# Group-normalised channel attention with residual, over pairs of images, through Gram matrices

A Trainium2 kernel in raw Bass, and a series of changes to it. Each change is traced through the code, then its result is given.

The kernel handles 16 images as 8 pairs. Each pair is three tiles of 2304 columns in one of three `x_sb` slots, and `for_pairs` peels step -1 and the last two steps around a loop over pairs 0 to 5. SP loads and stores, DVE takes the group-norm statistics, ACT and GpSimd make fp16 high and low halves, and PE builds a Gram matrix from which norms, scores and folded output weights follow. Step p finishes pair p, builds the Gram matrix of pair p + 1 and takes the statistics of pair p + 2. PSUM is held as two banks each for `g_ps`, `s_ps`, `t_ps` and `o_ps`, and many phases reuse the same bank. All ordering between engines is by hand-counted semaphores such as `x_in`, `bn_done`, `nrm_mm`, `ml_ok` and `out_ok`.

## The inputs

The reference program's inputs, by name, type and shape:

~~~text
x: float32 [16, 192, 48, 48]
L0_conv_w_qkv: float32 [192, 576]
L0_conv_temperature: float32 [1, 8, 1, 1]
L0_conv_w_out: float32 [192, 192]
L0_conv_b_out: float32 [192]
~~~

## The kernel

This version passes the check below.

~~~python
from contextlib import ExitStack
import numpy as np
import concourse.bass as bass
from concourse import mybir
ALU = mybir.AluOpType
ACT = mybir.ActivationFunctionType
F32 = mybir.dt.float32
F16 = mybir.dt.float16
BF16 = mybir.dt.bfloat16
AX_X = mybir.AxisListType.X
P = 128
HEADS = 8
CG = 6
GN_EPS = 1e-5
NORM_EPS = 1e-12
NX = 3
TOK_RING = 3
GN_COL = 400
X_SCALE = 1 / 8
M_SCALE = 8.0
W_SCALE = 16.0
A_SCALE = 16.0
NORM_FACTOR = W_SCALE * X_SCALE ** 2
LOGIT_FACTOR = NORM_FACTOR / (W_SCALE ** 2 * X_SCALE ** 2)
M_EVAC = M_SCALE / (W_SCALE ** 2 * A_SCALE)
G_C, G_HL, G_B = 192, 256, 448
def slot_is_vector(j):
    return j % 3 == 2
def preact_attention(nc, x, w_qkv, temperature, w_out, b_out, ident, groups, headmask, out):
    B, C, H, W = x.shape
    N = H * W
    D = C // HEADS
    C1 = C - P
    PAIRS = B // 2
    SLOTS = N // P
    HC = C // 2
    NH = HEADS // 2
    HALF = N // 2
    TILE = 3 * N
    BLOCKS = [(c, min(512, N - c)) for c in range(0, N, 512)]
    NB = len(BLOCKS)
    OUTS = [(t, c, w) for t in (0, 2, 1) for c, w in BLOCKS]
    NO = len(OUTS)
    NV = sum(slot_is_vector(j) for j in range(SLOTS))
    NA = SLOTS - NV
    CHUNKS = [(t, hf) for hf in (0, 1) for t in (0, 2, 1)]
    NC_ = len(CHUNKS)
    assert C == 192 and N % P == 0 and (2 * NO) % 2 == 0 and SLOTS % 6 == 0 and PAIRS % 2 == 0
    x_d = x.rearrange("b c h w -> b c (h w)")
    o_d = out.rearrange("b c h w -> b c (h w)")
    with ExitStack() as ctx:
        def sb(name, shape, dt=F32):
            return ctx.enter_context(nc.sbuf_tensor(name, shape, dt))
        def sem(name):
            return ctx.enter_context(nc.semaphore(name))
        x_sb = sb("x_sb", [P, NX * TILE])
        h_sb = sb("h_sb", [P, 2, 3, N], F16)
        l_sb = sb("l_sb", [P, 2, 3, N], F16)
        xn = sb("xn", [P, 2, HALF])
        tok = sb("tok", [P, TOK_RING, 2, 384], F16)
        w0 = sb("w0", [P, 3 * C])
        w1 = sb("w1", [P, 3 * C])
        wh0 = sb("wh0", [P, 2 * C], F16)
        wl0 = sb("wl0", [P, 2 * C], F16)
        wh1 = sb("wh1", [P, 2 * C], F16)
        wl1 = sb("wl1", [P, 2 * C], F16)
        wkh1 = sb("wkh1", [P, 2, C], F16)
        wkl1 = sb("wkl1", [P, 2, C], F16)
        wvh = sb("wvh", [HC, 2, C], F16)
        wvl = sb("wvl", [HC, 2, C], F16)
        woh = sb("woh", [HC, 2, C + P], F16)
        wol = sb("wol", [HC, 2, C + P], F16)
        id16 = sb("id16", [P, P], F16)
        grp = sb("grp", [P, 6, P], BF16)
        mask = sb("mask", [HC, HC])
        mask16 = sb("mask16", [HC, HC], F16)
        id32 = sb("id32", [HC, HC])
        ones = sb("ones", [P, 3], F16)
        minus_half = sb("minus_half", [P, 1])
        bias = sb("bias", [P, 3])
        tmp2 = sb("tmp2", [HC, 2])
        temp4 = sb("temp4", [HC, 4])
        bnst = sb("bnst", [P, 3, NB * 6])
        mv = sb("mv", [P, 3, 2])
        msq = sb("msq", [P, 3])
        parts = sb("parts", [P, 3, 3, 2], BF16)
        res1 = sb("res1", [P, 3, 2])
        res2 = sb("res2", [P, 3, 2])
        gsum = sb("gsum", [P, 3, 2])
        gvar = sb("gvar", [P, 3])
        grs = sb("grs", [P, 3])
        rb = sb("rb", [P, 2, 3])
        e16 = sb("e16", [P, 2, 320], F16)
        q16 = sb("q16", [P, 2, 2, 256], F16)
        z16 = sb("z16", [P, 2, C], F16)
        tq = sb("tq", [P, 3, 2, C], F16)
        pf = sb("pf", [P, 3, 2 * C])
        ph = sb("ph", [P, 3, 2 * C], F16)
        pl = sb("pl", [P, 3, 2 * C], F16)
        n8 = sb("n8", [HC, 8])
        r8 = sb("r8", [HC, 8])
        rk = sb("rk", [HC, 4])
        dq = sb("dq", [HC, 4, HC])
        rq = sb("rq", [HC, 4, HC])
        lg = sb("lg", [HC, 4, HC])
        lz = sb("lz", [HC, 4, D])
        ez = sb("ez", [HC, 4, D])
        mx = sb("mx", [HC, 4])
        sm = sb("sm", [HC, 4])
        a16 = sb("a16", [HC, 2, 4, D], F16)
        ax = sb("ax", [HC, 2, 4, NH, D], F16)
        vh = sb("vh", [HC, 2, 2 * C], F16)
        vl = sb("vl", [HC, 2, 2 * C], F16)
        mh0 = sb("mh0", [P, 2, C], F16)
        ml0 = sb("ml0", [P, 2, C], F16)
        mh1 = sb("mh1", [P, 3, P], F16)
        ml1 = sb("ml1", [P, 3, P], F16)
        st = xn[:, :, :].rearrange("p a n -> p (a n)")
        st_grp = st[:, 0:6 * P]
        st_id = st[:, 768:896]
        st_wo = st[0:HC, 896:896 + 2 * C].rearrange("p (j c) -> p j c", j=2)
        g_ps = ctx.enter_context(nc.psum_tensor("g_ps", [P, 2, 512], F32))
        s_ps = ctx.enter_context(nc.psum_tensor("s_ps", [P, 2, 512], F32))
        t_ps = ctx.enter_context(nc.psum_tensor("t_ps", [P, 2, 1024], F16))
        o_ps = ctx.enter_context(nc.psum_tensor("o_ps", [P, 2, 512], F32))
        z_ps = s_ps[:, 1, 0:C].bitcast(F16)
        c_in = sem("c_in")
        set_v = sem("set_v")
        fills = sem("fills")
        wv_tr = sem("wv_tr")
        x_in = [[sem(f"x_in{t}_{m}") for m in (0, 1)] for t in range(3)]
        stored = [sem(f"stored{t}") for t in range(3)]
        bn_done = sem("bn_done")
        aggr = sem("aggr")
        stat = sem("stat")
        gn_mm = sem("gn_mm")
        gstep = sem("gstep")
        norm = sem("norm")
        h_ok = sem("h_ok")
        xn_ok = sem("xn_ok")
        l_ok = sem("l_ok")
        tr_mm = sem("tr_mm")
        tok_a = sem("tok_a")
        tok_v = sem("tok_v")
        gram_mm = sem("gram_mm")
        e_ok = sem("e_ok")
        gfull = sem("gfull")
        gh_ok = sem("gh_ok")
        gl_ok = sem("gl_ok")
        z_mm = sem("z_mm")
        z_ok = sem("z_ok")
        t_mm = sem("t_mm")
        th_ok = sem("th_ok")
        tl_ok = sem("tl_ok")
        pf_ok = sem("pf_ok")
        ph_ok = sem("ph_ok")
        pl_ok = sem("pl_ok")
        nrm_mm = sem("nrm_mm")
        s_mm = sem("s_mm")
        n8_ok = sem("n8_ok")
        r8_ok = sem("r8_ok")
        dq_ok = sem("dq_ok")
        rk_ok = sem("rk_ok")
        rq_mm = sem("rq_mm")
        rq_ok = sem("rq_ok")
        var_ok = sem("var_ok")
        grs_ok = sem("grs_ok")
        soft = sem("soft")
        exp_ok = sem("exp_ok")
        attn_s = sem("attn_s")
        attn = sem("attn")
        v_mm = sem("v_mm")
        vh_ok = sem("vh_ok")
        vl_ok = sem("vl_ok")
        m_mm = sem("m_mm")
        mh_ok = sem("mh_ok")
        ml_ok = sem("ml_ok")
        out_mm = sem("out_mm")
        out_ok = sem("out_ok")
        STAT, GVAR, NORM, SOFT, ATTN = 6, 4, 2, 5, 5
        def need(eng, s, value):
            if not isinstance(value, int) or value > 0:
                eng.wait_ge(s, value)
        class Chain:
            def __init__(self, eng, s, base, length):
                self.eng, self.s, self.base, self.length, self.n = eng, s, base, length, 0
            def then(self, ins):
                ins.then_inc(self.s, 1)
                self.n += 1
                assert self.n <= self.length
                if self.n < self.length:
                    self.eng.wait_ge(self.s, self.base + self.n)
        def xcol(q, t, c, n):
            return x_sb[:, bass.ds((q % NX) * TILE + t * N + c, n)]
        def for_pairs(eng, step):
            step(-1)
            with eng.Fori(0, PAIRS // 2 - 1, 1) as i:
                for off in (0, 1):
                    step(2 * i + off, off, i)
            step(PAIRS - 2)
            step(PAIRS - 1)
        block = ctx.enter_context(nc.Block())
        @block.sync
        def _(sp):
            def fixed(v):
                return v if isinstance(v, int) else sp.snap(v)
            def ends(q):
                at, image = [fixed((q % NX) * TILE + t * N) for t in range(3)], [fixed(2 * q + b) for b in (0, 1)]
                def tile(dram, t):
                    rows = [(slice(0, P), slice(0, P), t // 2)] if t != 1 else \
                        [(slice(C1 * b, C1 * b + C1), slice(P, C), b) for b in (0, 1)]
                    return [(x_sb[part, bass.ds(at[t], N)],
                             dram[bass.ds(image[b], 1), chan, :].rearrange("o c n -> (o c) n")) for part, chan, b in rows]
                return tile
            def load(tile, par, t):
                for chip, dram in tile(x_d, t):
                    sp.dma_start(chip, dram).then_inc(x_in[t][par], 16)
            def store(tile, t):
                for chip, dram in tile(o_d, t):
                    sp.dma_start(dram, chip).then_inc(stored[t], 16)
            def step(p, par=None, half=None):
                if isinstance(p, int) and p < 0:
                    for q in (0, 1):
                        for t in (0, 2, 1):
                            load(ends(q), q, t)
                    sp.wait_ge(bn_done, 3)
                    return
                if not isinstance(p, int) or p + 2 < PAIRS:
                    tile, before = ends(p + 2), {n: fixed(p * n) for n in (16, 32)}
                    for t in (0, 2, 1):
                        need(sp, stored[t], before[32 if t == 1 else 16])
                        load(tile, par, t)
                tile, done = ends(p), [fixed(p * NO + (k + 1) * NB) for k in range(3)]
                for k, t in enumerate((0, 2, 1)):
                    sp.wait_ge(out_ok, done[k])
                    store(tile, t)
            for_pairs(sp, step)
            for t in range(3):
                sp.wait_ge(stored[t], PAIRS * (32 if t == 1 else 16))
        @block.gpsimd
        def _(pool):
            def split(q, par, cs):
                for c in cs:
                    t, hf = CHUNKS[c]
                    pool.wait_ge(h_ok, q * NC_ + c + 1)
                    pool.wait_ge(xn_ok, q * NC_ + c + 1)
                    if c == 0:
                        need(pool, out_mm, (q - 1) * NO)
                    nc.gpsimd.tensor_tensor(l_sb[:, par, t, hf * HALF:hf * HALF + HALF], xn[:, c % 2, :],
                                            h_sb[:, par, t, hf * HALF:hf * HALF + HALF], ALU.subtract).then_inc(l_ok, 1)
            def group_power(q):
                pool.wait_ge(var_ok, q + 1)
                nc.gpsimd.tensor_tensor(grs[:, :], gvar[:, :], minus_half[:, :].to_broadcast([P, 3]), ALU.pow
                                        ).then_inc(grs_ok, 1)
            def norm_power(q):
                pool.wait_ge(n8_ok, q + 1)
                nc.gpsimd.tensor_tensor(r8[:, :], n8[:, :], minus_half[0:HC, :].to_broadcast([HC, 8]), ALU.pow
                                        ).then_inc(r8_ok, 1)
            def low_products(q):
                for k in range(3):
                    pool.wait_ge(ph_ok, 3 * q + k + 1)
                    nc.gpsimd.tensor_tensor(pl[:, k, :], pf[:, k, :], ph[:, k, :], ALU.subtract).then_inc(pl_ok, 1)
            def step(p, par=None, half=None):
                first = isinstance(p, int) and p < 0
                par = p % 2 if isinstance(p, int) else par
                if first:
                    group_power(0)
                    split(0, 0, range(NC_))
                more, norm_next = (not isinstance(p, int) or p + k < PAIRS for k in (1, 2))
                if norm_next:
                    group_power(p + 2)
                if more:
                    low_products(p + 1)
                if norm_next:
                    split(p + 2, par, range(2))
                if more:
                    norm_power(p + 1)
                if norm_next:
                    split(p + 2, par, range(2, NC_))
            pool.wait_ge(fills, 1)
            for_pairs(pool, step)
        @block.scalar
        def _(act):
            act.dma_start(st_grp, groups).then_inc(c_in, 16)
            act.dma_start(st_id, ident).then_inc(c_in, 16)
            act.dma_start(w0[:, :], w_qkv[0:P, :]).then_inc(c_in, 16)
            act.dma_start(w1[0:C1, :], w_qkv[P:C, :]).then_inc(c_in, 16)
            act.dma_start(w1[C1:P, :], w_qkv[P:C, :]).then_inc(c_in, 16)
            act.dma_start(mask[:, :], headmask).then_inc(c_in, 16)
            act.dma_start(st_wo, w_out.rearrange("(j p) c -> p j c", j=2)).then_inc(c_in, 16)
            with nc.allow_non_contiguous_dma(reason="biases and temperatures, once"):
                act.dma_start(bias[:, 0:1], b_out[0:P].rearrange("(p o) -> p o", o=1)).then_inc(c_in, 16)
                act.dma_start(bias[0:C1, 1:2], b_out[P:C].rearrange("(p o) -> p o", o=1)).then_inc(c_in, 16)
                act.dma_start(bias[C1:P, 1:2], b_out[P:C].rearrange("(p o) -> p o", o=1)).then_inc(c_in, 16)
                t_d = temperature.rearrange("a (j g) b c -> (a b c g) j", j=2)
                for g in range(NH):
                    act.dma_start(tmp2[g * D:g * D + D, :], t_d[g:g + 1, :].to_broadcast([D, 2])).then_inc(c_in, 16)
            def split(q, par, cs):
                for c in cs:
                    t, hf = CHUNKS[c]
                    if c == 0:
                        act.wait_ge(norm, (q + 1) * NORM)
                        need(act, out_mm, (q - 1) * NO)
                        if isinstance(q, int) and q == 0:
                            act.wait_ge(set_v, 2)
                    need(act, l_ok, q * NC_ + c - 1)
                    src = xcol(q, t, hf * HALF, HALF)
                    nc.scalar.activation(xn[:, c % 2, :], src, ACT.Identity,
                                         bias=rb[:, 1, t:t + 1], scale=rb[:, 0, t:t + 1]).then_inc(xn_ok, 1)
                    nc.scalar.activation(h_sb[:, par, t, hf * HALF:hf * HALF + HALF], src, ACT.Identity,
                                         bias=rb[:, 1, t:t + 1], scale=rb[:, 0, t:t + 1]).then_inc(h_ok, 1)
            def to_tok(q, j):
                act.wait_ge(tr_mm, q * SLOTS + j + 1)
                need(act, gram_mm, q * SLOTS + j + 1 - TOK_RING)
                nc.scalar.copy(tok[:, j % TOK_RING, :, :].rearrange("p b n -> p (b n)"), t_ps[:, j % 2, 0:768]
                               ).then_inc(tok_a, 1)
            def spread_norms(q):
                act.wait_ge(rq_mm, q + 1)
                nc.scalar.copy(rq[:, :, :].rearrange("p a c -> p (a c)"), s_ps[0:HC, 0, 0:4 * HC]).then_inc(rq_ok, 1)
            def exp(q):
                act.wait_ge(soft, (q + 1) * SOFT)
                nc.scalar.activation(ez[:, :, :], lz[:, :, :], ACT.Exp).then_inc(exp_ok, 1)
            def high_v(q):
                for b in (0, 1):
                    act.wait_ge(v_mm, 2 * q + b + 1)
                    nc.scalar.copy(vh[:, b, :], s_ps[0:HC, b, 0:2 * C]).then_inc(vh_ok, 1)
            def high_m(q):
                act.wait_ge(fills, 1)
                act.wait_ge(m_mm, 2 * q + 1)
                need(act, out_mm, q * NO)
                nc.scalar.mul(mh0[:, :, :].rearrange("p b c -> p (b c)"), s_ps[:, 0, 0:2 * C], M_EVAC).then_inc(mh_ok, 1)
                act.wait_ge(m_mm, 2 * q + 2)
                m1 = mh1[:, :, :].rearrange("p t c -> p (t c)")
                nc.scalar.mul(m1[0:C1, 0:C], s_ps[0:C1, 1, 0:C], M_EVAC)
                nc.scalar.mul(m1[C1:P, C:2 * C], s_ps[C1:P, 1, 0:C], M_EVAC).then_inc(mh_ok, 1)
            def small_gram(q):
                act.wait_ge(gram_mm, (q + 1) * SLOTS)
                for b in (0, 1):
                    nc.scalar.copy(e16[:, b, :], g_ps[:, b, G_C:512]).then_inc(e_ok, 1)
            def high_gram(q):
                for b in (0, 1):
                    act.wait_ge(gfull, 2 * q + b + 1)
                    nc.scalar.copy(q16[:, b, 0, :], g_ps[:, b, 0:256]).then_inc(gh_ok, 1)
            def high_t(q, k):
                src = g_ps[:, k, :] if k < 2 else s_ps[:, 0, :]
                act.wait_ge(t_mm, 3 * q + k + 1)
                nc.scalar.copy(tq[:, k, 0, :], src[:, 0:C]).then_inc(th_ok, 1)
            def high_p(q, k):
                act.wait_ge(pf_ok, 3 * q + k + 1)
                nc.scalar.copy(ph[:, k, :], pf[:, k, :]).then_inc(ph_ok, 1)
            LATE = 2
            def step(p, par=None, half=None):
                first = isinstance(p, int) and p < 0
                loop = not isinstance(p, int)
                par = p % 2 if not loop else par
                if first:
                    split(0, 0, range(NC_))
                gram, small = loop or p + 1 < PAIRS, not first
                late = {1: NC_ - 2, 4: NC_ - 1}
                for j in range(SLOTS):
                    if gram and not slot_is_vector(j):
                        to_tok(p + 1, j)
                    if gram and not first and j in late:
                        split(p + 1, 1 - par, [late[j]])
                    if small and j == 1:
                        spread_norms(p)
                    if small and j == 5:
                        exp(p)
                    if small and j == 10:
                        high_v(p)
                    if small and j == 13:
                        high_m(p)
                if gram:
                    small_gram(p + 1)
                    high_gram(p + 1)
                    high_t(p + 1, 0)
                    for k in (1, 2):
                        high_t(p + 1, k)
                        high_p(p + 1, k - 1)
                    high_p(p + 1, 2)
                if loop or p + 2 < PAIRS:
                    split(p + 2, par, range(NC_ - LATE))
            for_pairs(act, step)
        @block.vector
        def _(dve):
            V = nc.vector
            V.memset(minus_half[:, :], -0.5)
            V.memset(ones[:, 0:1], 1.0)
            V.memset(ones[0:C1, 1:2], 1.0)
            V.memset(ones[C1:P, 1:2], 0.0)
            V.memset(ones[0:C1, 2:3], 0.0)
            V.memset(ones[C1:P, 2:3], 1.0)
            V.memset(wl1[C1:P, :], 0.0)
            for z in (wkh1, wkl1):
                V.memset(z[C1:P, 0, :], 0.0)
                V.memset(z[0:C1, 1, :], 0.0)
            V.memset(mh1[:, :, :], 0.0)
            V.memset(ml1[:, :, :], 0.0).then_inc(fills, 1)
            dve.wait_ge(c_in, 16 * (10 + NH))
            V.tensor_copy(grp[:, :, :].rearrange("p a m -> p (a m)"), st_grp)
            V.tensor_copy(id16[:, :], st_id)
            V.tensor_copy(id32[:, :], st_id[0:HC, 0:HC])
            V.tensor_copy(mask16[:, :], mask[:, :])
            V.tensor_scalar(temp4[:, 0:2], tmp2[:, :], LOGIT_FACTOR, None, ALU.mult)
            V.tensor_scalar(temp4[:, 2:4], tmp2[:, :], LOGIT_FACTOR, None, ALU.mult)
            V.tensor_copy(bias[:, 2:3], bias[:, 0:1])
            qk = slice(0, 2 * C)
            V.tensor_scalar(wh0[:, :], w0[:, qk], W_SCALE, None, ALU.mult)
            V.tensor_scalar(wh1[:, :], w1[:, qk], W_SCALE, None, ALU.mult)
            for b in (0, 1):
                V.tensor_scalar(wkh1[C1 * b:C1 * b + C1, b, :], w1[C1 * b:C1 * b + C1, C:2 * C], W_SCALE, None, ALU.mult)
            V.tensor_scalar(woh[:, :, 0:C], st_wo, W_SCALE, None, ALU.mult)
            V.tensor_scalar(woh[:, :, C:C + P], st_wo[:, :, 0:P], W_SCALE, None, ALU.mult).then_inc(set_v, 1)
            dve.wait_ge(set_v, 1)
            dve.wait_ge(fills, 1)
            def low(dst, src, hi):
                return V.scalar_tensor_tensor(out=dst, in0=src, scalar=W_SCALE, in1=hi, op0=ALU.mult, op1=ALU.subtract)
            low(wl0[:, :], w0[:, qk], wh0[:, :])
            low(wl1[0:C1, :], w1[0:C1, qk], wh1[0:C1, :])
            for b in (0, 1):
                r = slice(C1 * b, C1 * b + C1)
                low(wkl1[r, b, :], w1[r, C:2 * C], wkh1[r, b, :])
            low(wol[:, :, 0:C], st_wo, woh[:, :, 0:C])
            low(wol[:, :, C:C + P], st_wo[:, :, 0:P], woh[:, :, C:C + P]).then_inc(set_v, 1)
            dve.wait_ge(wv_tr, 1)
            wv_ps = s_ps[0:HC, 0, 0:2 * C].rearrange("p (j c) -> p j c", j=2)
            V.tensor_scalar(wvh[:, :, :], wv_ps, W_SCALE, None, ALU.mult).then_inc(set_v, 1)
            dve.wait_ge(set_v, 3)
            low(wvl[:, :, :], wv_ps, wvh[:, :, :]).then_inc(set_v, 1)
            def piece(q, par, half, k):
                t, (c, w) = (0, 2, 1)[k // NB], BLOCKS[k % NB]
                if k % NB == 0:
                    dve.wait_ge(x_in[t][par], (half + 1) * (32 if t == 1 else 16))
                ins = V.bn_stats(bnst[:, t, 6 * (k % NB):6 * (k % NB) + 6], xcol(q, t, c, w))
                if k % NB == NB - 1:
                    ins.then_inc(bn_done, 1)
            def channel_stats(q):
                dve.wait_ge(bn_done, 3 * q + 3)
                V.memset(msq[:, :], 0.0)
                for t in range(3):
                    V.bn_aggr(mv[:, t, :], bnst[:, t, :]).then_inc(aggr, 1)
                dve.wait_ge(aggr, 3 * q + 3)
                ch = Chain(dve, stat, q * STAT, STAT)
                ch.then(V.tensor_tensor(msq[:, :], mv[:, :, 0], mv[:, :, 0], ALU.mult))
                ch.then(V.tensor_tensor(mv[:, :, 1], mv[:, :, 1], msq[:, :], ALU.add))
                ch.then(V.tensor_copy(parts[:, 0, :, :], mv[:, :, :]))
                ch.then(V.tensor_tensor(res1[:, :, :], mv[:, :, :], parts[:, 0, :, :], ALU.subtract))
                ch.then(V.tensor_copy(parts[:, 1, :, :], res1[:, :, :]))
                ch.then(V.tensor_tensor(parts[:, 2, :, :], res1[:, :, :], parts[:, 1, :, :], ALU.subtract))
            def group_variance(q):
                dve.wait_ge(gn_mm, q + 1)
                ch = Chain(dve, gstep, q * GVAR, GVAR)
                ch.then(V.tensor_reduce(gsum[:, :, :],
                                        s_ps[:, 1, GN_COL:GN_COL + 18].rearrange("p (t a s) -> p t s a", t=3, a=3),
                                        AX_X, ALU.add))
                ch.then(V.tensor_scalar(gsum[:, :, :], gsum[:, :, :], 1 / CG, None, ALU.mult))
                ch.then(V.tensor_tensor(gvar[:, :], gsum[:, :, 0], gsum[:, :, 0], ALU.mult))
                ch.then(V.tensor_tensor(gvar[:, :], gsum[:, :, 1], gvar[:, :], ALU.subtract))
                dve.wait_ge(gstep, (q + 1) * GVAR)
                V.tensor_scalar(gvar[:, :], gvar[:, :], GN_EPS, GN_EPS, ALU.add, ALU.max).then_inc(var_ok, 1)
            def scale_shift(q):
                dve.wait_ge(grs_ok, q + 1)
                need(dve, h_ok, q * NC_)
                ch = Chain(dve, norm, q * NORM, NORM)
                ch.then(V.tensor_scalar(rb[:, 0, :], grs[:, :], X_SCALE, None, ALU.mult))
                ch.then(V.scalar_tensor_tensor(out=rb[:, 1, :], in0=gsum[:, :, 0], scalar=-1.0, in1=rb[:, 0, :],
                                               op0=ALU.mult, op1=ALU.mult))
            def to_tok(q, j):
                dve.wait_ge(tr_mm, q * SLOTS + j + 1)
                need(dve, gram_mm, q * SLOTS + j + 1 - TOK_RING)
                V.tensor_copy(tok[:, j % TOK_RING, :, :].rearrange("p b n -> p (b n)"), t_ps[:, j % 2, 0:768]
                              ).then_inc(tok_v, 1)
            def norms(q):
                dve.wait_ge(nrm_mm, q + 1)
                V.tensor_scalar(n8[:, :], s_ps[0:HC, 0, 0:8], NORM_EPS ** 2 * NORM_FACTOR, None, ALU.max
                                ).then_inc(n8_ok, 1)
            def diagonals(q):
                dve.wait_ge(r8_ok, q + 1)
                V.tensor_tensor(dq[:, :, :], r8[:, 4:8].unsqueeze(2).to_broadcast([HC, 4, HC]),
                                id32[:, :].unsqueeze(1).to_broadcast([HC, 4, HC]), ALU.mult).then_inc(dq_ok, 1)
                V.tensor_tensor(rk[:, :], r8[:, 0:4], temp4[:, :], ALU.mult).then_inc(rk_ok, 1)
            def softmax_in(q):
                dve.wait_ge(rq_ok, q + 1)
                dve.wait_ge(s_mm, q + 1)
                dve.wait_ge(rk_ok, q + 1)
                ch = Chain(dve, soft, q * SOFT, SOFT)
                ch.then(V.tensor_tensor(lg[:, :, :].rearrange("p a c -> p (a c)"), s_ps[0:HC, 1, 0:4 * HC],
                                        rq[:, :, :].rearrange("p a c -> p (a c)"), ALU.mult))
                ch.then(V.tensor_reduce(lz[:, :, :], lg[:, :, :].rearrange("p a (g d) -> p a d g", g=NH), AX_X, ALU.add))
                ch.then(V.tensor_tensor(lz[:, :, :], lz[:, :, :], rk[:, :].unsqueeze(2).to_broadcast([HC, 4, D]), ALU.mult))
                ch.then(V.tensor_reduce(mx[:, :], lz[:, :, :], AX_X, ALU.max))
                ch.then(V.tensor_tensor(lz[:, :, :], lz[:, :, :], mx[:, :].unsqueeze(2).to_broadcast([HC, 4, D]),
                                        ALU.subtract))
            def softmax_out(q):
                dve.wait_ge(exp_ok, q + 1)
                ch = Chain(dve, attn, q * ATTN, ATTN)
                ch.then(V.tensor_reduce(sm[:, :], ez[:, :, :], AX_X, ALU.add))
                ch.then(V.reciprocal(sm[:, :], sm[:, :]))
                ch.then(V.scalar_tensor_tensor(out=lz[:, :, :], in0=ez[:, :, :], scalar=A_SCALE,
                                               in1=sm[:, :].unsqueeze(2).to_broadcast([HC, 4, D]),
                                               op0=ALU.mult, op1=ALU.mult))
                V.tensor_copy(a16[:, 0, :, :], lz[:, :, :]).then_inc(attn_s, 1)
                dve.wait_ge(attn_s, 2 * q + 1)
                V.tensor_tensor(a16[:, 1, :, :], lz[:, :, :], a16[:, 0, :, :], ALU.subtract).then_inc(attn_s, 1)
                dve.wait_ge(attn_s, 2 * q + 2)
                m4 = mask16[:, :].rearrange("p (g d) -> p g d", g=NH)
                for i in (0, 1):
                    for a in range(4):
                        ins = V.tensor_tensor(ax[:, i, a, :, :], a16[:, i, a, :].unsqueeze(1).to_broadcast([HC, NH, D]),
                                              m4, ALU.mult)
                    ch.then(ins)
            def low_v(q):
                for b in (0, 1):
                    dve.wait_ge(vh_ok, 2 * q + b + 1)
                    V.tensor_tensor(vl[:, b, :], s_ps[0:HC, b, 0:2 * C], vh[:, b, :], ALU.subtract).then_inc(vl_ok, 1)
            def low_m(q):
                def lowm(dst, src, hi):
                    return V.scalar_tensor_tensor(out=dst, in0=src, scalar=M_EVAC, in1=hi, op0=ALU.mult, op1=ALU.subtract)
                dve.wait_ge(mh_ok, 2 * q + 1)
                need(dve, out_mm, q * NO)
                lowm(ml0[:, :, :].rearrange("p b c -> p (b c)"), s_ps[:, 0, 0:2 * C],
                     mh0[:, :, :].rearrange("p b c -> p (b c)")).then_inc(ml_ok, 1)
                dve.wait_ge(mh_ok, 2 * q + 2)
                h1, l1 = (m[:, :, :].rearrange("p t c -> p (t c)") for m in (mh1, ml1))
                lowm(l1[0:C1, 0:C], s_ps[0:C1, 1, 0:C], h1[0:C1, 0:C])
                lowm(l1[C1:P, C:2 * C], s_ps[C1:P, 1, 0:C], h1[C1:P, C:2 * C]).then_inc(ml_ok, 1)
            def low_gram(q):
                for b in (0, 1):
                    dve.wait_ge(gh_ok, 2 * q + b + 1)
                    V.tensor_tensor(q16[:, b, 1, :], g_ps[:, b, 0:256], q16[:, b, 0, :], ALU.subtract
                                    ).then_inc(gl_ok, 1)
            def z_copy(q):
                dve.wait_ge(z_mm, q + 1)
                V.tensor_copy(z16[:, :, :].rearrange("p b c -> p (b c)"), z_ps).then_inc(z_ok, 1)
            def low_t(q, k):
                src = g_ps[:, k, :] if k < 2 else s_ps[:, 0, :]
                dve.wait_ge(th_ok, 3 * q + k + 1)
                w = (w0 if k < 2 else w1)[:, qk]
                V.tensor_tensor(pf[:, k, :], src[:, 0:2 * C], w, ALU.mult).then_inc(pf_ok, 1)
                V.tensor_tensor(tq[:, k, 1, :], src[:, 0:C], tq[:, k, 0, :], ALU.subtract).then_inc(tl_ok, 1)
            def result(q, par, n):
                t, c, w = OUTS[n]
                dve.wait_ge(out_mm, q * NO + n + 1)
                xs = xcol(q, t, c, w)
                V.scalar_tensor_tensor(out=xs, in0=o_ps[:, (par + n) % 2, 0:w], scalar=bias[:, t:t + 1], in1=xs,
                                       op0=ALU.add, op1=ALU.add).then_inc(out_ok, 1)
            def step(p, par=None, half=None):
                first = isinstance(p, int) and p < 0
                loop = not isinstance(p, int)
                if not loop:
                    par, half = p % 2, p // 2
                if first:
                    for k in range(3 * NB):
                        piece(0, 0, 0, k)
                    channel_stats(0)
                    group_variance(0)
                    scale_shift(0)
                gram, small, norm_next = loop or p + 1 < PAIRS, not first, loop or p + 2 < PAIRS
                pieces = list(range(3 * NB)) if norm_next else []
                if small:
                    diagonals(p)
                for j in range(SLOTS):
                    if gram and slot_is_vector(j):
                        to_tok(p + 1, j)
                    if small and j == 2:
                        softmax_in(p)
                    if small and j == 5:
                        softmax_out(p)
                    if small and j == 11:
                        low_v(p)
                    if small and j == 14:
                        low_m(p)
                    if j >= 6 and pieces:
                        piece(p + 2, par, half + 1, pieces.pop(0))
                for n in range(NO):
                    if small:
                        result(p, par, n)
                    if gram and n == 1:
                        low_gram(p + 1)
                    if pieces:
                        piece(p + 2, par, half + 1, pieces.pop(0))
                    if gram and n == 3:
                        z_copy(p + 1)
                    if norm_next and n == 4:
                        channel_stats(p + 2)
                    if norm_next and n == 6:
                        group_variance(p + 2)
                    if norm_next and n == 7:
                        scale_shift(p + 2)
                    if gram and n == 10:
                        norms(p + 1)
                    if gram and n in (5, 7, 8):
                        low_t(p + 1, {5: 0, 7: 1, 8: 2}[n])
            for_pairs(dve, step)
        @block.tensor
        def _(pe):
            def mm(dst, lhs, rhs, start, stop=False):
                return nc.tensor.matmul(dst, lhs, rhs, start=start, stop=stop, skip_group_check=True)
            pe.wait_ge(c_in, 16 * (10 + NH))
            for j in (0, 1):
                cols = slice(2 * C + HC * j, 2 * C + HC * j + HC)
                nc.tensor.transpose(s_ps[0:HC, 0, C * j:C * j + P], w0[:, cols], st_id)
                last = nc.tensor.transpose(s_ps[0:HC, 0, C * j + P:C * j + C], w1[0:C1, cols], st_id[0:C1, 0:C1])
            last.then_inc(wv_tr, 1)
            def group_sums(q):
                pe.wait_ge(stat, (q + 1) * STAT)
                for dst, srcs in ((0, ((0, 0), (1, 4))), (1, ((1, 1), (0, 2), (2, 3))), (2, ((2, 0), (1, 5)))):
                    for k, (src, g) in enumerate(srcs):
                        last = mm(s_ps[:, 1, GN_COL + 6 * dst:GN_COL + 6 * dst + 6], grp[:, g, :],
                                  parts[:, :, src, :], k == 0, k == len(srcs) - 1)
                last.then_inc(gn_mm, 1)
            def transposes(q, par, j):
                if j < 2:
                    need(pe, tok_v, q * NV)
                    need(pe, tok_a, q * NA)
                elif slot_is_vector(j - 2):
                    pe.wait_ge(tok_v, q * NV + (j - 2) // 3 + 1)
                else:
                    pe.wait_ge(tok_a, q * NA + (j - 2) - (j - 1) // 3 + 1)
                if j == 0:
                    pe.wait_ge(h_ok, q * NC_ + 3)
                    pe.wait_ge(l_ok, q * NC_ + 3)
                if j * P == HALF:
                    pe.wait_ge(h_ok, q * NC_ + 6)
                    pe.wait_ge(l_ok, q * NC_ + 6)
                bank = t_ps[:, j % 2, 0:768].rearrange("p (b n) -> p b n", b=2)
                px = slice(P * j, P * j + P)
                for b in (0, 1):
                    nc.tensor.transpose(bank[:, b, 0:P], h_sb[:, par, 2 * b, px], id16[:, :])
                    nc.tensor.transpose(bank[:, b, 256:384], l_sb[:, par, 2 * b, px], id16[:, :])
                nc.tensor.transpose(bank[:, :, P:P + C1], h_sb[:, par, 1, px], id16[:, :])
                nc.tensor.transpose(bank[:, :, P + C1:P + 2 * C1], l_sb[:, par, 1, px], id16[:, :]).then_inc(tr_mm, 1)
            def gram(q, j):
                if slot_is_vector(j):
                    pe.wait_ge(tok_v, q * NV + j // 3 + 1)
                else:
                    pe.wait_ge(tok_a, q * NA + j - (j + 1) // 3 + 1)
                if j == 0:
                    need(pe, tl_ok, 3 * q)
                    need(pe, pf_ok, 3 * q)
                first, end = j == 0, j == SLOTS - 1
                for b in (0, 1):
                    s = tok[:, j % TOK_RING, b, :]
                    bank = g_ps[:, b, :]
                    mm(bank.rearrange("p (r c) -> p r c", r=2)[:, :, 0:C], s[:, 0:P], s[:, 0:384], first)
                    mm(bank[:, G_C:G_C + C1], s[:, P:256], s[:, P:C], False)
                    last = mm(bank[:, G_B:G_B + C1], s[:, 256:384], s[:, P:C], False)
                last.then_inc(gram_mm, 1)
            def finish_gram(q):
                for b in (0, 1):
                    pe.wait_ge(e_ok, 2 * q + b + 1)
                    bank, e = g_ps[:, b, :], e16[:, b, :]
                    mm(bank[:, 0:P], e[:, 128:256], id16[:, :], False)
                    mm(bank[:, 0:P], id16[:, :], e[:, 128:256], False)
                    mm(bank[:, P:C], id16[:, :], e[:, 64:128], False)
                    mm(bank[:, P:C], id16[:, :], e[:, 256:320], False)
                    mm(bank[0:C1, G_C:G_C + C1], e[C1:P, 0:C1], id16[C1:P, C1:P], False)
                    mm(bank[0:C1, G_C:G_C + C1], id16[C1:P, C1:P], e[C1:P, 0:C1], False, True).then_inc(gfull, 1)
            def gram_weights(q, ready):
                z = z16
                if not ready:
                    pe.wait_ge(gl_ok, 2 * q + 2)
                else:
                    pe.wait_ge(z_ok, q + 1)
                for b in (0, 1):
                    dst = g_ps[:, b, 0:2 * C]
                    hi, lo = (q16[:, b, i, 0:P] for i in (0, 1))
                    if not ready:
                        mm(dst, hi, wh0[:, :], True)
                        mm(dst, hi, wl0[:, :], False)
                        mm(dst, lo, wh0[:, :], False)
                    else:
                        mm(dst, z[:, b, 0:P], wh1[:, :], False)
                        mm(dst, z[:, b, 0:P], wl1[:, :], False, True).then_inc(t_mm, 1)
                if not ready:
                    need(pe, ml_ok, 2 * q)
                for k in (range(3, 5) if ready else range(3)):
                    for b in (0, 1):
                        dst = s_ps[C1 * b:C1 * b + C1, 0, 0:2 * C]
                        hi, lo = (q16[:, b, i, P:C] for i in (0, 1))
                        lhs, rhs = ((hi, wh0), (hi, wl0), (lo, wh0), (z[:, b, P:C], wh1), (z[:, b, P:C], wl1))[k]
                        last = mm(dst, lhs, rhs[:, :], k == 0, k == 4)
                if ready:
                    last.then_inc(t_mm, 1)
                    return
                for b in (0, 1):
                    for i in (0, 1):
                        rows = slice(C1 * i, C1 * i + C1)
                        nc.tensor.transpose(z_ps[rows, C * b:C * b + P], q16[:, b, i, P:C], id16[:, :])
                        last = nc.tensor.transpose(z_ps[rows, C * b + P:C * b + C], q16[0:C1, b, i, C:256],
                                                   id16[0:C1, 0:C1])
                last.then_inc(z_mm, 1)
            def norms_and_scores(q):
                pe.wait_ge(ph_ok, 3 * q + 3)
                pe.wait_ge(pl_ok, 3 * q + 3)
                pe.wait_ge(tl_ok, 3 * q + 3)
                for m in range(8):
                    b, j = m // 2 % 2, m % 2
                    cols = slice((C if m < 4 else 0) + HC * j, (C if m < 4 else 0) + HC * j + HC)
                    terms = [(ph[:, b, cols], 0), (pl[:, b, cols], 0), (ph[:, 2, cols], 1 + b), (pl[:, 2, cols], 1 + b)]
                    for k, (lhs, o) in enumerate(terms):
                        last = mm(s_ps[0:HC, 0, m:m + 1], lhs, ones[:, o:o + 1], k == 0, k == 3)
                last.then_inc(nrm_mm, 1)
                for b in (0, 1):
                    for j in (0, 1):
                        kc = slice(HC * j, HC * j + HC)
                        wk = slice(C + HC * j, C + HC * j + HC)
                        dst = s_ps[0:HC, 1, HC * (2 * b + j):HC * (2 * b + j) + HC]
                        terms = [(wh0[:, wk], tq[:, b, 0, kc]), (wh0[:, wk], tq[:, b, 1, kc]), (wl0[:, wk], tq[:, b, 0, kc]),
                                 (wkh1[:, b, kc], tq[:, 2, 0, kc]), (wkh1[:, b, kc], tq[:, 2, 1, kc]),
                                 (wkl1[:, b, kc], tq[:, 2, 0, kc])]
                        for k, (lhs, rhs) in enumerate(terms):
                            last = mm(dst, lhs, rhs, k == 0, k == 5)
                last.then_inc(s_mm, 1)
            def spread_norms(q):
                pe.wait_ge(dq_ok, q + 1)
                mm(s_ps[0:HC, 0, 0:4 * HC], mask[:, :], dq[:, :, :].rearrange("p a c -> p (a c)"), True, True
                   ).then_inc(rq_mm, 1)
            def attn_values(q):
                pe.wait_ge(attn, (q + 1) * ATTN)
                for b in (0, 1):
                    for j in (0, 1):
                        a_hi, a_lo = (ax[:, i, 2 * b + j, :, :].rearrange("p g d -> p (g d)") for i in (0, 1))
                        dst = s_ps[0:HC, b, C * j:C * j + C]
                        mm(dst, a_hi, wvh[:, j, :], True)
                        mm(dst, a_hi, wvl[:, j, :], False)
                        last = mm(dst, a_lo, wvh[:, j, :], False, True)
                    last.then_inc(v_mm, 1)
            def folded_weights(q):
                pe.wait_ge(vl_ok, 2 * q + 2)
                for b in (0, 1):
                    for j in (0, 1):
                        c0 = C * j
                        dst = s_ps[:, 0, C * b:C * b + C]
                        mm(dst, vh[:, b, c0:c0 + P], woh[:, j, 0:C], j == 0)
                        mm(dst, vh[:, b, c0:c0 + P], wol[:, j, 0:C], False)
                        last = mm(dst, vl[:, b, c0:c0 + P], woh[:, j, 0:C], False, j == 1)
                last.then_inc(m_mm, 1)
                for j in (0, 1):
                    for k in range(3):
                        for b in (0, 1):
                            v, wo = ((vh, woh), (vh, wol), (vl, woh))[k]
                            last = mm(s_ps[C1 * b:C1 * b + C1, 1, 0:C], v[:, b, C * j + P:C * j + C],
                                      wo[:, j, P * b:P * b + C], j == 0 and k == 0, j == 1 and k == 2)
                last.then_inc(m_mm, 1)
            def result(q, par, n):
                t, c, w = OUTS[n]
                if n == 0:
                    pe.wait_ge(ml_ok, 2 * q + 2)
                need(pe, out_ok, q * NO + (n - 1 if n >= 2 else 0))
                dst = o_ps[:, (par + n) % 2, 0:w]
                h, l = (a[:, par, :, c:c + w] for a in (h_sb, l_sb))
                if t != 1:
                    b = t // 2
                    mm(dst, mh0[:, b, 0:P], h[:, t, :], True)
                    mm(dst, mh0[:, b, 0:P], l[:, t, :], False)
                    mm(dst, mh1[:, t, :], h[:, 1, :], False)
                    mm(dst, mh1[:, t, :], l[:, 1, :], False)
                    mm(dst, ml0[:, b, 0:P], h[:, t, :], False)
                    mm(dst, ml1[:, t, :], h[:, 1, :], False, True).then_inc(out_mm, 1)
                else:
                    mm(dst, mh1[:, 1, :], h[:, 1, :], True)
                    mm(dst, mh1[:, 1, :], l[:, 1, :], False)
                    mm(dst, ml1[:, 1, :], h[:, 1, :], False)
                    for k, (m, a) in enumerate(((mh0, h), (mh0, l), (ml0, h))):
                        for b in (0, 1):
                            last = mm(dst[C1 * b:C1 * b + C1, :], m[:, b, P:C], a[:, 2 * b, :], False, k == 2)
                    last.then_inc(out_mm, 1)
            def step(p, par=None, half=None):
                first = isinstance(p, int) and p < 0
                loop = not isinstance(p, int)
                par = p % 2 if not loop else par
                if first:
                    pe.wait_ge(set_v, 4)
                    pe.wait_ge(fills, 1)
                    group_sums(0)
                more, small, norm_next = loop or p + 1 < PAIRS, not first, loop or p + 2 < PAIRS
                if more:
                    transposes(p + 1, 1 - par, 0)
                    transposes(p + 1, 1 - par, 1)
                for j in range(SLOTS):
                    if more:
                        gram(p + 1, j)
                        if j + 2 < SLOTS:
                            transposes(p + 1, 1 - par, j + 2)
                    if small and j == 0:
                        spread_norms(p)
                    if small and j == 8:
                        attn_values(p)
                    if small and j == 11:
                        folded_weights(p)
                for n in range(NO):
                    if small:
                        result(p, par, n)
                    if more and n == 0:
                        finish_gram(p + 1)
                    if more and n == 2:
                        gram_weights(p + 1, False)
                    if more and n == 4:
                        gram_weights(p + 1, True)
                    if norm_next and n == 5:
                        group_sums(p + 2)
                    if more and n == 9:
                        norms_and_scores(p + 1)
            for_pairs(pe, step)
def constants():
    C, C1 = 192, 64
    channel = [np.arange(P), P + np.arange(P) % C1, np.arange(P)]
    image = [np.zeros(P, int), np.arange(P) // C1, np.ones(P, int)]
    grp = np.zeros((P, 6, P), np.float32)
    for n, (src, dst) in enumerate(((0, 0), (1, 1), (0, 1), (2, 1), (1, 0), (1, 2))):
        grp[:, n, :] = ((channel[src] // CG)[:, None] == (channel[dst] // CG)[None]) & \
            (image[src][:, None] == image[dst][None])
    head = np.arange(C // 2) // (C // HEADS)
    return {"ident": np.eye(P, dtype=np.float32), "groups": grp.reshape(P, 6 * P),
            "headmask": (head[:, None] == head[None]).astype(np.float32)}
_INS = ['x', 'L0_conv_w_qkv', 'L0_conv_temperature', 'L0_conv_w_out', 'L0_conv_b_out']
_OUTS = [((16, 192, 48, 48), 'float32')]
def kernel(**inputs):
    import numpy as _np
    import concourse.bacc as _bacc
    from concourse import mybir as _mybir
    from concourse.bass_utils import run_bass_kernel_spmd as _run
    nc = _bacc.Bacc("TRN2", target_bir_lowering=False, num_devices=1)
    arrays, args = {}, []
    given = {name: _np.ascontiguousarray(inputs[name]) for name in _INS}
    given.update(constants())
    for name, a in given.items():
        arrays[f"in_{name}_dram"] = a
        args.append(nc.dram_tensor(f"in_{name}_dram", a.shape, _mybir.dt.from_np(a.dtype), kind="ExternalInput").ap())
    for i, (shape, dtype) in enumerate(_OUTS):
        dt = _mybir.dt.from_np(_np.dtype(dtype))
        args.append(nc.dram_tensor(f"out_{i}_dram", shape, dt, kind="ExternalOutput").ap())
    preact_attention(nc, *args)
    r = _run(nc, [arrays], core_ids=[0])
    got = tuple(r.results[0][f"out_{i}_dram"] for i in range(len(_OUTS)))
    return got[0]
~~~

## The check

Each version is built for the chip and then run in the instruction-level simulator with its race detector on. The run must end, and the outputs must be finite and agree with the reference within bounds. A version can fail by a data race (a PSUM bank conflict among them), a semaphore race, a deadlock, NaN or inf, wrong values, a read of memory that it has not written, or a refusal by the build. The simulator fills memory that was never written with NaN and refuses most reads of bytes that still belong to an earlier tile.

## Change 1, to the kernel above

~~~diff
--- before.py
+++ after.py
@@ -202,38 +202,38 @@
         block = ctx.enter_context(nc.Block())
         @block.sync
         def _(sp):
-            def fixed(v):
-                return v if isinstance(v, int) else sp.snap(v)
-            def ends(q):
-                at, image = [fixed((q % NX) * TILE + t * N) for t in range(3)], [fixed(2 * q + b) for b in (0, 1)]
-                def tile(dram, t):
-                    rows = [(slice(0, P), slice(0, P), t // 2)] if t != 1 else \
-                        [(slice(C1 * b, C1 * b + C1), slice(P, C), b) for b in (0, 1)]
-                    return [(x_sb[part, bass.ds(at[t], N)],
-                             dram[bass.ds(image[b], 1), chan, :].rearrange("o c n -> (o c) n")) for part, chan, b in rows]
-                return tile
-            def load(tile, par, t):
-                for chip, dram in tile(x_d, t):
-                    sp.dma_start(chip, dram).then_inc(x_in[t][par], 16)
-            def store(tile, t):
-                for chip, dram in tile(o_d, t):
-                    sp.dma_start(dram, chip).then_inc(stored[t], 16)
+            def load(q, par, t):
+                if t != 1:
+                    sp.dma_start(xcol(q, t, 0, N), x_d[bass.ds(2 * q + t // 2, 1), 0:P, :].rearrange("o c n -> (o c) n")
+                                 ).then_inc(x_in[t][par], 16)
+                else:
+                    for b in (0, 1):
+                        sp.dma_start(x_sb[C1 * b:C1 * b + C1, bass.ds((q % NX) * TILE + N, N)],
+                                     x_d[bass.ds(2 * q + b, 1), P:C, :].rearrange("o c n -> (o c) n")
+                                     ).then_inc(x_in[1][par], 16)
+            def store(q, t):
+                if t != 1:
+                    sp.dma_start(o_d[bass.ds(2 * q + t // 2, 1), 0:P, :].rearrange("o c n -> (o c) n"), xcol(q, t, 0, N)
+                                 ).then_inc(stored[t], 16)
+                else:
+                    for b in (0, 1):
+                        sp.dma_start(o_d[bass.ds(2 * q + b, 1), P:C, :].rearrange("o c n -> (o c) n"),
+                                     x_sb[C1 * b:C1 * b + C1, bass.ds((q % NX) * TILE + N, N)]
+                                     ).then_inc(stored[1], 16)
             def step(p, par=None, half=None):
                 if isinstance(p, int) and p < 0:
                     for q in (0, 1):
                         for t in (0, 2, 1):
-                            load(ends(q), q, t)
-                    sp.wait_ge(bn_done, 3)
+                            load(q, q, t)
                     return
                 if not isinstance(p, int) or p + 2 < PAIRS:
-                    tile, before = ends(p + 2), {n: fixed(p * n) for n in (16, 32)}
+                    sp.wait_ge(bn_done, 3 * p + 3)
                     for t in (0, 2, 1):
-                        need(sp, stored[t], before[32 if t == 1 else 16])
-                        load(tile, par, t)
-                tile, done = ends(p), [fixed(p * NO + (k + 1) * NB) for k in range(3)]
+                        need(sp, stored[t], p * (32 if t == 1 else 16))
+                        load(p + 2, par, t)
                 for k, t in enumerate((0, 2, 1)):
-                    sp.wait_ge(out_ok, done[k])
-                    store(tile, t)
+                    sp.wait_ge(out_ok, p * NO + (k + 1) * NB)
+                    store(p, t)
             for_pairs(sp, step)
             for t in range(3):
                 sp.wait_ge(stored[t], PAIRS * (32 if t == 1 else 16))
@@ -472,7 +472,7 @@
                               ).then_inc(tok_v, 1)
             def norms(q):
                 dve.wait_ge(nrm_mm, q + 1)
-                V.tensor_scalar(n8[:, :], s_ps[0:HC, 0, 0:8], NORM_EPS ** 2 * NORM_FACTOR, None, ALU.max
+                V.tensor_scalar(n8[:, :], s_ps[0:HC, 1, 384:392], NORM_EPS ** 2 * NORM_FACTOR, None, ALU.max
                                 ).then_inc(n8_ok, 1)
             def diagonals(q):
                 dve.wait_ge(r8_ok, q + 1)
@@ -699,7 +699,7 @@
                     cols = slice((C if m < 4 else 0) + HC * j, (C if m < 4 else 0) + HC * j + HC)
                     terms = [(ph[:, b, cols], 0), (pl[:, b, cols], 0), (ph[:, 2, cols], 1 + b), (pl[:, 2, cols], 1 + b)]
                     for k, (lhs, o) in enumerate(terms):
-                        last = mm(s_ps[0:HC, 0, m:m + 1], lhs, ones[:, o:o + 1], k == 0, k == 3)
+                        last = mm(s_ps[0:HC, 1, 384 + m:385 + m], lhs, ones[:, o:o + 1], k == 0, k == 3)
                 last.then_inc(nrm_mm, 1)
                 for b in (0, 1):
                     for j in (0, 1):
~~~

The sync block's load and store now compute addresses and wait values in place instead of snapping them, the bn_done wait moves into each loading step as 3 * p + 3, and the norms move to s_ps bank 1, columns 384:392. Two things are to be checked: whether norms can read bank 1 safely beside the score matmuls, and whether bn_done protects each x_in count before load raises it.

`norms_and_scores` issues 32 norm matmuls, eight columns of four terms, into `s_ps[0:HC, 1, 384 + m:385 + m]`; the last raises `nrm_mm`. The next lines on PE are 24 score matmuls into columns 0 to 383 of the same bank, partitions 0 to 95. PE's waits on `ph_ok`, `pl_ok` and `tl_ok` stand before both groups, and none stands between them. On DVE, `norms` waits only for `nrm_mm` and then reads columns 384:392 on partitions 0 to 95. `n8_ok` is awaited only by `norm_power` on GpSimd, so PE does not wait for that read before the score matmuls.

The score writes and the read therefore meet unordered in one bank. The Trainium skill's page "PSUM — Partial Sum Buffer" says that two engines collide by bank and 32-partition quadrant even at disjoint columns, and that colliding reads return wrong data.

The load side is in order. Each pair adds three to `bn_done`, so 3 * p + 3 means that `piece` has passed all its `x_in` waits for pair p before `load(p + 2, par, t)` raises those counts. The version breaks at the read in `norms`.

Verdict: it fails with a data race.

Result: the version failed with a data race.

~~~text
PsumBankConflict: PSUM bank conflict (core 0): DVE READ(s_ps) and the earlier PE WRITE(s_ps) both use PSUM bank 3, partitions 0-31, and nothing orders them: the earlier instruction is PE instruction #325 and engine DVE is only synchronized with PE instructions through #306. Two engines may not access one 2048-byte PSUM bank within the same 32-partition quadrant at the same time, reads included and whether or not their bytes overlap (here partitions 0-95 on PE and 0-95 on DVE): the bank is one single-ported RAM per partition and the hardware does not arbitrate. On trn2 the NEFF runs to completion and NRT reports TRAINIUM_NC_ERROR_TYPE_PSUM_COLLISION (NRT_EXEC_COMPLETED_WITH_ERR, code 1004), a colliding read can return corrupted data and a colliding Activation or DVE write is mostly dropped; measured for every pairing of a PE write, an Activation read or write and a DVE read or write in one block, clean across quadrants and across banks. Order the two with a semaphore wait, or put them on different banks. (neuron-cc's scheduler fences such pairs, in a pass concourse does not run; Tile serializes the accesses to each PSUM bank.)
[cut]
~~~

## Change 2, to the kernel above

~~~diff
--- before.py
+++ after.py
@@ -223,10 +223,10 @@
                     for q in (0, 1):
                         for t in (0, 2, 1):
                             load(ends(q), q, t)
-                    sp.wait_ge(bn_done, 3)
                     return
                 if not isinstance(p, int) or p + 2 < PAIRS:
-                    tile, before = ends(p + 2), {n: fixed(p * n) for n in (16, 32)}
+                    tile, read, before = ends(p + 2), fixed(3 * p + 3), {n: fixed(p * n) for n in (16, 32)}
+                    sp.wait_ge(bn_done, read)
                     for t in (0, 2, 1):
                         need(sp, stored[t], before[32 if t == 1 else 16])
                         load(tile, par, t)
~~~

The sync engine's single wait for bn_done to reach 3 is replaced by a wait in every loading step for a snapped 3 * p + 3. Two things are to be checked: whether bn_done can reach that value without any load or store the sync engine issues later, and whether the additional snapped value read fits beside the others that step holds inside the loop.

`bn_done` rises three times per pair, on the last block of each tile in `piece`. DVE makes the 15 `piece` calls of pair p in its step p - 2, or in step -1 for pairs 0 and 1. They wait for `x_in` of pair p, which SP loads in step p - 2, or in step -1. SP raises only `x_in` and `stored`; `stored` is awaited by SP alone, and `x_in` only in `piece`. The results mixed among those calls belong to pair p - 2 and use pairs loaded before. So 3 * p + 3 needs neither `load` of pair p + 2 nor the stores of pair p, and no circle closes. At p = 0 the wait is for 3, before pair 2 raises `x_in[t][0]`.

In the loading half, `ends(p + 2)` holds five snapped values, `before` two and `read` one: eight. In the storing half, `ends(p)` holds five and `done` three, also eight, with the first eight no longer used. The peak of live values is therefore unchanged. The peeled steps 6 and 7 load nothing, since 6 + 2 is not below 8.

Verdict: it passes the check.

Result: the version passed the check.

## Change 3, on top of change 2

~~~diff
--- before.py
+++ after.py
@@ -205,11 +205,11 @@
             def fixed(v):
                 return v if isinstance(v, int) else sp.snap(v)
             def ends(q):
-                at, image = [fixed((q % NX) * TILE + t * N) for t in range(3)], [fixed(2 * q + b) for b in (0, 1)]
+                at, image = fixed((q % NX) * TILE), [fixed(2 * q + b) for b in (0, 1)]
                 def tile(dram, t):
                     rows = [(slice(0, P), slice(0, P), t // 2)] if t != 1 else \
                         [(slice(C1 * b, C1 * b + C1), slice(P, C), b) for b in (0, 1)]
-                    return [(x_sb[part, bass.ds(at[t], N)],
+                    return [(x_sb[part, bass.ds(at + t * N, N)],
                              dram[bass.ds(image[b], 1), chan, :].rearrange("o c n -> (o c) n")) for part, chan, b in rows]
                 return tile
             def load(tile, par, t):
@@ -472,7 +472,7 @@
                               ).then_inc(tok_v, 1)
             def norms(q):
                 dve.wait_ge(nrm_mm, q + 1)
-                V.tensor_scalar(n8[:, :], s_ps[0:HC, 0, 0:8], NORM_EPS ** 2 * NORM_FACTOR, None, ALU.max
+                V.tensor_scalar(n8[:, :], s_ps[0:HC, 1, 384:392], NORM_EPS ** 2 * NORM_FACTOR, None, ALU.max
                                 ).then_inc(n8_ok, 1)
             def diagonals(q):
                 dve.wait_ge(r8_ok, q + 1)
~~~

In ends, one snapped slot base replaces three snapped tile offsets, with t * N added when x_sb is sliced, and norms now reads s_ps bank 1, columns 384:392. Two things are to be checked: whether at + t * N addresses the same x_sb columns for every load and store, and whether the columns norms reads hold the sums norms_and_scores has written when nrm_mm rises.

`at` is now (q % 3) * 6912, and the slice takes `bass.ds(at + t * N, N)`. With N = 2304 the tiles start 0, 2304 and 4608 past the base and end at 6912, which is TILE. These are the columns that `xcol` uses, for loads and stores alike, so this place holds.

`norms_and_scores` still writes its eight sums to `s_ps[0:HC, 0, m:m + 1]`, bank 0, and raises `nrm_mm` on the last. PE then issues 24 score matmuls into `s_ps[0:HC, 1, ...]` with no wait between. `norms` waits for `nrm_mm` alone and now reads bank 1 on partitions 0 to 95, the bank and quadrants that the scores are being written to. Nothing orders that DVE read against even the first score matmul. A PSUM bank does not serve two engines in one quadrant at once, so this is a race whatever the columns.

There is a second fault: in bank 1 the scores end at column 383 and the group sums start at 400, so 384:392 is never written. The accesses already conflict at the read, before any value in `n8` is consumed.

Verdict: it fails with a data race.

Result: the version failed with a data race.

~~~text
PsumBankConflict: PSUM bank conflict (core 0): DVE READ(s_ps) and the earlier PE WRITE(s_ps) both use PSUM bank 3, partitions 0-31, and nothing orders them: the earlier instruction is PE instruction #307 and engine DVE is only synchronized with PE instructions through #306. Two engines may not access one 2048-byte PSUM bank within the same 32-partition quadrant at the same time, reads included and whether or not their bytes overlap (here partitions 0-95 on PE and 0-95 on DVE): the bank is one single-ported RAM per partition and the hardware does not arbitrate. On trn2 the NEFF runs to completion and NRT reports TRAINIUM_NC_ERROR_TYPE_PSUM_COLLISION (NRT_EXEC_COMPLETED_WITH_ERR, code 1004), a colliding read can return corrupted data and a colliding Activation or DVE write is mostly dropped; measured for every pairing of a PE write, an Activation read or write and a DVE read or write in one block, clean across quadrants and across banks. Order the two with a semaphore wait, or put them on different banks. (neuron-cc's scheduler fences such pairs, in a pass concourse does not run; Tile serializes the accesses to each PSUM bank.)
[cut]
~~~

## Change 4, on top of change 2

~~~diff
--- before.py
+++ after.py
@@ -202,38 +202,37 @@
         block = ctx.enter_context(nc.Block())
         @block.sync
         def _(sp):
-            def fixed(v):
-                return v if isinstance(v, int) else sp.snap(v)
-            def ends(q):
-                at, image = [fixed((q % NX) * TILE + t * N) for t in range(3)], [fixed(2 * q + b) for b in (0, 1)]
-                def tile(dram, t):
-                    rows = [(slice(0, P), slice(0, P), t // 2)] if t != 1 else \
-                        [(slice(C1 * b, C1 * b + C1), slice(P, C), b) for b in (0, 1)]
-                    return [(x_sb[part, bass.ds(at[t], N)],
-                             dram[bass.ds(image[b], 1), chan, :].rearrange("o c n -> (o c) n")) for part, chan, b in rows]
-                return tile
-            def load(tile, par, t):
-                for chip, dram in tile(x_d, t):
-                    sp.dma_start(chip, dram).then_inc(x_in[t][par], 16)
-            def store(tile, t):
-                for chip, dram in tile(o_d, t):
-                    sp.dma_start(dram, chip).then_inc(stored[t], 16)
+            def load(q, par, t):
+                if t != 1:
+                    sp.dma_start(xcol(q, t, 0, N), x_d[bass.ds(2 * q + t // 2, 1), 0:P, :].rearrange("o c n -> (o c) n")
+                                 ).then_inc(x_in[t][par], 16)
+                else:
+                    for b in (0, 1):
+                        sp.dma_start(x_sb[C1 * b:C1 * b + C1, bass.ds((q % NX) * TILE + N, N)],
+                                     x_d[bass.ds(2 * q + b, 1), P:C, :].rearrange("o c n -> (o c) n")
+                                     ).then_inc(x_in[1][par], 16)
+            def store(q, t):
+                if t != 1:
+                    sp.dma_start(o_d[bass.ds(2 * q + t // 2, 1), 0:P, :].rearrange("o c n -> (o c) n"), xcol(q, t, 0, N)
+                                 ).then_inc(stored[t], 16)
+                else:
+                    for b in (0, 1):
+                        sp.dma_start(o_d[bass.ds(2 * q + b, 1), P:C, :].rearrange("o c n -> (o c) n"),
+                                     x_sb[C1 * b:C1 * b + C1, bass.ds((q % NX) * TILE + N, N)]
+                                     ).then_inc(stored[1], 16)
             def step(p, par=None, half=None):
                 if isinstance(p, int) and p < 0:
                     for q in (0, 1):
                         for t in (0, 2, 1):
-                            load(ends(q), q, t)
+                            load(q, q, t)
                     return
                 if not isinstance(p, int) or p + 2 < PAIRS:
-                    tile, read, before = ends(p + 2), fixed(3 * p + 3), {n: fixed(p * n) for n in (16, 32)}
-                    sp.wait_ge(bn_done, read)
                     for t in (0, 2, 1):
-                        need(sp, stored[t], before[32 if t == 1 else 16])
-                        load(tile, par, t)
-                tile, done = ends(p), [fixed(p * NO + (k + 1) * NB) for k in range(3)]
+                        need(sp, stored[t], p * (32 if t == 1 else 16))
+                        load(p + 2, par, t)
                 for k, t in enumerate((0, 2, 1)):
-                    sp.wait_ge(out_ok, done[k])
-                    store(tile, t)
+                    sp.wait_ge(out_ok, p * NO + (k + 1) * NB)
+                    store(p, t)
             for_pairs(sp, step)
             for t in range(3):
                 sp.wait_ge(stored[t], PAIRS * (32 if t == 1 else 16))
@@ -472,7 +471,7 @@
                               ).then_inc(tok_v, 1)
             def norms(q):
                 dve.wait_ge(nrm_mm, q + 1)
-                V.tensor_scalar(n8[:, :], s_ps[0:HC, 0, 0:8], NORM_EPS ** 2 * NORM_FACTOR, None, ALU.max
+                V.tensor_scalar(n8[:, :], s_ps[0:HC, 1, 384:392], NORM_EPS ** 2 * NORM_FACTOR, None, ALU.max
                                 ).then_inc(n8_ok, 1)
             def diagonals(q):
                 dve.wait_ge(r8_ok, q + 1)
@@ -699,7 +698,7 @@
                     cols = slice((C if m < 4 else 0) + HC * j, (C if m < 4 else 0) + HC * j + HC)
                     terms = [(ph[:, b, cols], 0), (pl[:, b, cols], 0), (ph[:, 2, cols], 1 + b), (pl[:, 2, cols], 1 + b)]
                     for k, (lhs, o) in enumerate(terms):
-                        last = mm(s_ps[0:HC, 0, m:m + 1], lhs, ones[:, o:o + 1], k == 0, k == 3)
+                        last = mm(s_ps[0:HC, 1, 384 + m:385 + m], lhs, ones[:, o:o + 1], k == 0, k == 3)
                 last.then_inc(nrm_mm, 1)
                 for b in (0, 1):
                     for j in (0, 1):
~~~

The sync block's load and store compute addresses and wait values in place without snaps, its bn_done wait is removed, and the norms are written to and read from s_ps bank 1, columns 384:392. Two things are to be checked: whether x_in[t][par] cannot be raised for pair p + 2 before piece has passed its wait for pair p, and whether norms' read is safe beside the score matmuls.

In step -1 SP loads pairs 0 and 1 and returns without a wait. The t = 0 tile of pair 0 takes `x_in[0][0]` to 16. In the loop's first step, p is 0 and `need(sp, stored[t], p * (32 if t == 1 else 16))` asks for 0, so it passes at once. `load(p + 2, par, t)` then issues pair 2's tile with parity 0, on the same semaphore, towards 32. SP's first wait on DVE, for `out_ok`, comes after these loads.

DVE's `piece(0, 0, 0, k)` waits for `x_in[0][0]` to reach 16, and no line makes pair 2's load follow that wait. Each DMA posts its 16 increments from engines that finish independently, so 16 can be a mixture of both transfers, and `bn_stats` may read columns of pair 0 that have not landed. The wait has two possible sources.

The norms hold a second fault: `norms` reads `s_ps` bank 1 after `nrm_mm` while PE writes scores there unordered. It is met later, because DVE opens step -1 with `piece` and reaches `norms(0)` only at n == 10.

Verdict: it fails with a semaphore race.

Result: the version failed with a semaphore race.

~~~text
SemaphoreRace: DVE (I-1156) waits for semaphore $104 x_in0_0 >= 16, which can be met by SP (I-52) (incremented it to 16) and also by SP (I-86) (incremented it to 32): on hardware the wait may pass after either.
~~~

## Change 5, on top of change 2

~~~diff
--- before.py
+++ after.py
@@ -205,11 +205,11 @@
             def fixed(v):
                 return v if isinstance(v, int) else sp.snap(v)
             def ends(q):
-                at, image = [fixed((q % NX) * TILE + t * N) for t in range(3)], [fixed(2 * q + b) for b in (0, 1)]
+                at, image = fixed((q % NX) * TILE), [fixed(2 * q + b) for b in (0, 1)]
                 def tile(dram, t):
                     rows = [(slice(0, P), slice(0, P), t // 2)] if t != 1 else \
                         [(slice(C1 * b, C1 * b + C1), slice(P, C), b) for b in (0, 1)]
-                    return [(x_sb[part, bass.ds(at[t], N)],
+                    return [(x_sb[part, bass.ds(at + t * N, N)],
                              dram[bass.ds(image[b], 1), chan, :].rearrange("o c n -> (o c) n")) for part, chan, b in rows]
                 return tile
             def load(tile, par, t):
@@ -699,7 +699,7 @@
                     cols = slice((C if m < 4 else 0) + HC * j, (C if m < 4 else 0) + HC * j + HC)
                     terms = [(ph[:, b, cols], 0), (pl[:, b, cols], 0), (ph[:, 2, cols], 1 + b), (pl[:, 2, cols], 1 + b)]
                     for k, (lhs, o) in enumerate(terms):
-                        last = mm(s_ps[0:HC, 0, m:m + 1], lhs, ones[:, o:o + 1], k == 0, k == 3)
+                        last = mm(s_ps[0:HC, 1, 384 + m:385 + m], lhs, ones[:, o:o + 1], k == 0, k == 3)
                 last.then_inc(nrm_mm, 1)
                 for b in (0, 1):
                     for j in (0, 1):
~~~

In ends, one snapped slot base with t * N added replaces three snapped offsets, and norms_and_scores writes its eight sums to s_ps bank 1, columns 384 to 391. Two things are to be checked: whether the columns that norms reads after nrm_mm are those the sums were written to, and whether at + t * N gives each load and store its proper columns of x_sb.

`norms_and_scores` puts its sums in bank 1, columns 384 to 391, but `norms` still reads `s_ps[0:HC, 0, 0:8]`, bank 0. The last writer there is `gram_weights(q, True)` at n == 4, whose `dst = s_ps[C1 * b:C1 * b + C1, 0, 0:2 * C]` accumulates Gram-times-weight products. PE's next write to bank 0 is `spread_norms`, which waits for `dq_ok`, after the read. The earlier readers are done, since `norms_and_scores` waits for `tl_ok` at 3q + 3. The read is ordered and finds written, finite numbers; they are simply not the norms.

`ALU.max` lifts negative products to 1e-24 * 0.25, and `norm_power` turns that floor into about 2e12. `r8` scales the scores through both `rq` and `rk`, so `softmax_in` works on false logits for every pair, and subtracting `mx` keeps the result finite.

`at` is (q % 3) * 6912, and adding t * 2304 gives starts 0, 2304 and 4608 within the slot, the columns `xcol` uses. Loads and stores are placed properly. The output carries wrong attention weights.

Verdict: it gives wrong values.

Result: the version gave wrong values.

~~~text
output 0 (16, 192, 48, 48): relative error 9.394e-01 (under 2e-2 is asked for); farthest at (8, 89, 16, 44): -6.0591535568237305 for -0.2808398902416229
~~~
